# A change to a kernel

A Trainium2 kernel in Tile. Each change is traced through the code before it is run; then its result is given, and at the end why.

## The inputs

From the reference program:

~~~python
kernel_name = 'mk_prb_d1_jaxref_r4_ea2a1b'
~~~

The reference program's inputs, by name, type and shape:

~~~text
L0_attn_u: float32 [1, 2048, 1024]
L0_attn_Lambda_ri: float32 [64, 2]
L0_attn_p_ri: float32 [64, 2]
L0_attn_q_ri: float32 [64, 2]
L0_attn_Vc_ri: float32 [64, 64, 2]
L0_attn_Ct_ri: float32 [1, 64, 2]
L0_attn_Bp: float32 [64, 1]
L0_attn_D: float32 [1]
L0_attn_log_step: float32 [1]
L0_ffn_gate_Wq: int32 [2752, 512]
L0_ffn_up_Wq: int32 [2752, 512]
L0_ffn_down_Wq: int32 [1024, 1376]
L0_ffn_gate_scale: float32 [2752, 16]
L0_ffn_gate_zero: float32 [2752, 16]
L0_ffn_up_scale: float32 [2752, 16]
L0_ffn_up_zero: float32 [2752, 16]
L0_ffn_down_scale: float32 [1024, 43]
L0_ffn_down_zero: float32 [1024, 43]
~~~

## The kernel

This version passes the check below.

~~~python
import numpy as np
import concourse.bass as bass
from concourse import mybir
F16 = mybir.dt.float16
F32 = mybir.dt.float32
I32 = mybir.dt.int32
AF = mybir.ActivationFunctionType
ALU = mybir.AluOpType
PSUM = bass.MemoryType.PSUM
DRAM = bass.MemoryType.DRAM
P = 128
T = 2048
H = 1024
INTER = 2752
NPAIR = 10
NJ = 21
N_GRAN = 2 * NJ + 1 + 2 * NPAIR + 2
G_MIX = 2 * NJ
G_WD = G_MIX + 1
S4_AT = 8
BEHIND = {4: 13, 8: (1, 1, 5)}
WD_AT = (4, 5, 6, 7, 12, 13, 14, 15, 16, 17)
XS_AT = range(10, 16)
XS_ORDER = (0, 1, 3, 4, 5, 7)
G_WP = G_WD + 2 * NPAIR
XS = 64.0
WS = 1024.0
HS = 4.0
KS = 64.0
EPS = 1e-5
OFF = np.array([64 * b + 2 * (31 - r) + n for b in range(2) for n in range(2) for r in range(32)])
PROD = {1: (0, 3), 2: (1, 1), 3: (6, 0), 4: (3, 6), 5: (2, 2), 6: (5, 5), 7: (4, 4)}
GROUPS = [(0, 4), (4, 7), (7, 10)]
class Engine:
    def __init__(self, tc, engine):
        self.tc, self.engine, self.pin, self.last = tc, engine, False, None
    def __getattr__(self, name):
        method = getattr(self.engine, name)
        def issue(*args, **kw):
            if not self.pin:
                return method(*args, **kw)
            if self.last is None:
                self.last = method(*args, **kw)
            else:
                with self.tc.issue_after(self.last.ins):
                    self.last = method(*args, **kw)
            return self.last
        return issue
def build(nc, tc, x, xp, raw_d, sz_d, par_d, vct_d, tab_d, csrow_d, out):
    from contextlib import ExitStack
    es = ExitStack()
    with es:
        pool = lambda name, **k: es.enter_context(tc.tile_pool(name=name, **k))
        dr = pool("dr", bufs=1, space=DRAM)
        cst = pool("cst", bufs=1)
        u8 = pool("u8", bufs=14)
        hp_ = pool("h", bufs=10)
        hfp = pool("hf", bufs=3)
        psp = pool("ps", bufs=8, space=PSUM)
        XSP = [[dr.tile([P, 2, 4, 512], F16, name=f"XSP{c}{f}") for f in range(4)] for c in range(2)]
        HSP = [dr.tile([7, P, NPAIR, 1024], F16, name=f"HSP{c}") for c in range(2)]
        HPL = [dr.tile([P, 2, 3, 512], F16, name=f"HPL{c}") for c in range(2)]
        WDN = dr.tile([7, P, NPAIR, 1024], F16, name="WDN")
        WPN = dr.tile([P, 2, 2048], F16, name="WPN")
        KP = dr.tile([2, 1280], F16, name="KP")
        def htile(name):
            return hp_.tile([P, 512], F32, tag="h", name=name)
        def bank(name):
            return psp.tile([P, 512], F32, tag="ps", name=name)
        V, A = Engine(tc, nc.vector), Engine(tc, nc.scalar)
        SP, G, PE = Engine(tc, nc.sync), nc.gpsimd, nc.tensor
        warm = cst.tile([P, 1], F32, name="warm")
        G.memset(warm, 0.0)
        A.activation(warm, warm, AF.Silu)
        mhalf = cst.tile([P, 1], F32, name="mhalf")
        G.memset(mhalf, -0.5)
        xf = {}
        def xtile(cp, f):
            if (cp, f) not in xf:
                xf[cp, f] = u8.tile([P, 2, 4, 512], F16, tag="u8", name=f"x{cp}_{f}")
            return xf[cp, f]
        def split(dst, src):
            A.copy(dst[:, 0], src)
            V.tensor_tensor(dst[:, 1], src, dst[:, 0], ALU.subtract)
        def to_xt(cp, f, s, src):
            SP.dma_start_transpose(
                xtile(cp, f).rearrange("p a b c -> p (a b) c")[:, :, s * P : (s + 1) * P],
                src.rearrange("p a b -> p (a b)"),
            )
        def piece(name):
            return hfp.tile([P, 2, 2, 512], F16, tag="hf", name=name)
        xin = {}
        def fetch(*ts):
            for t in ts:
                xin[t] = u8.tile([P, 2048], F32, tag="u8", name=f"n{t}")
                SP.dma_start(xin[t][:, 0:1024], xp[t * P : (t + 1) * P, :])
        rs, los = {}, {}
        def norm_stat(t):
            st = cst.tile([P, 2, 6], F32, tag="st", bufs=3, name=f"st{t}")
            for i in range(2):
                V.bn_stats(st[:, i, :], xin[t][:, 512 * i : 512 * i + 512])
            mv = cst.tile([P, 2], F32, tag="mv", bufs=3, name=f"mv{t}")
            V.bn_aggr(mv, st)
            r = rs[t] = cst.tile([P, 2], F32, tag="rs", bufs=3, name=f"rs{t}")
            G.tensor_scalar(r[:, 0:1], mv[:, 1:2], EPS, XS**-2, ALU.add, ALU.mult)
            G.tensor_tensor(r[:, 0:1], r[:, 0:1], mhalf, ALU.pow)
            G.tensor_scalar(r[:, 1:2], mv[:, 0:1], r[:, 0:1], -1.0, ALU.mult, ALU.mult)
        def halves(t):
            pc = xin[t][:, 1024:2048].bitcast(F16).rearrange("p (a b c) -> p a b c", a=2, b=2)
            return xin[t][:, 0:1024].rearrange("p (a b) -> p a b", a=2), pc
        def norm_hi(t):
            xv, pc = halves(t)
            A.activation(xv, xv, AF.Identity, bias=rs[t][:, 1:2], scale=rs[t][:, 0:1])
            A.copy(pc[:, :, 0], xv)
        def norm_lo(t):
            xv, pc = halves(t)
            los[t] = V.tensor_tensor(pc[:, :, 1], xv, pc[:, :, 0], ALU.subtract)
            cp, c, s = t // 8, t // 4 % 2, t % 4
            for i in range(2):
                to_xt(cp, (3, 1, 7, 0)[2 * c + i], s, pc[:, i])
        def norm(t):
            norm_stat(t)
            norm_hi(t)
            norm_lo(t)
        def combine(cp):
            def hl(f, half):
                return [xtile(cp, f)[:, i, 2 * half : 2 * half + 2, :] for i in range(2)]
            sub, add = ALU.subtract, ALU.add
            a = [None, None]
            def into(half, f0, sign, f1, dst):
                h0, l0 = hl(f0, half)
                if f1 is None:
                    V.tensor_tensor(dst, h0, a[half], sub)
                    V.tensor_tensor(dst, dst, l0, add)
                else:
                    h1, l1 = hl(f1, half)
                    V.tensor_tensor(dst, h0, h1, sub)
                    V.tensor_tensor(dst, dst, l0, add)
                    V.tensor_tensor(dst, dst, l1, sub)
            def less(half, f):
                for part in hl(f, half):
                    V.tensor_tensor(a[half], a[half], part, sub)
            def hi(half, f, src):
                A.copy(hl(f, half)[0], src)
            def lo(half, f, src):
                h, l = hl(f, half)
                los[cp, half, f] = V.tensor_tensor(l, src, h, sub)
            for half in range(2):
                a[half] = (piece(f"ta{cp}{half}").rearrange("p a b c -> p (a b c)").bitcast(F32)
                           .rearrange("p (a b) -> p a b", a=2))
                into(half, 7, sub, 3, a[half])
                hi(half, 2, a[half])
                yield
            for half in range(2):
                lo(half, 2, a[half])
                into(half, 0, sub, None, a[half])
                hi(half, 5, a[half])
                yield
            c = [xtile(cp, 4).rearrange("p a b c -> p a (b c)").bitcast(F32)[:, :, 512 * half : 512 * half + 512]
                 for half in range(2)]
            for half in range(2):
                lo(half, 5, a[half])
                into(half, 1, sub, None, c[half])
                hi(half, 6, c[half])
                yield
            for half in range(2):
                less(half, 3)
                lo(half, 6, c[half])
                hi(half, 4, a[half])
                yield
            for half in range(2):
                lo(half, 4, a[half])
        ea = ExitStack()
        with ea:
            poola = lambda name, **k: ea.enter_context(tc.tile_pool(name=name, **k))
            wfp = poola("wf", bufs=4)
            natp = poola("nat", bufs=2)
            dqp = poola("dq", bufs=2)
            rawt = {}
            def load_raw(gi):
                raw = dqp.tile([P, 16, 32], I32, tag="raw", name=f"raw{gi}")
                ld = SP if gi < 4 or gi == G_MIX else G
                ld.dma_start(raw, raw_d[gi].rearrange("p (a b) -> p a b", a=16))
                sz = dqp.tile([P, 2, 16], F32, tag="sz", bufs=4, name=f"sz{gi}")
                ld.dma_start(sz, sz_d[gi])
                return raw, sz
            def unpack(gi):
                raw, sz = load_raw(gi) if gi not in rawt else rawt.pop(gi)
                w = dqp.tile([P, 7, 256], F32, tag="w", bufs=2, name=f"w{gi}")
                wv = w.rearrange("p a b -> p (a b)")[:, 0:1024]
                q = wv.bitcast(I32).rearrange("p (a b c) -> p a b c", a=16, b=2)
                V.tensor_scalar(q[:, :, 0, :], raw, 4, 15, ALU.logical_shift_right, ALU.bitwise_and)
                V.tensor_scalar(q[:, :, 1, :], raw, 15, None, ALU.bitwise_and)
                return w, sz
            def scale_v(w, sz):
                w3 = w.rearrange("p a b -> p (a b)")[:, 0:1024].rearrange("p (a b) -> p a b", a=16)
                bc = lambda k: sz[:, k].unsqueeze(2).to_broadcast([P, 16, 64])
                V.tensor_tensor(w3, w3.bitcast(I32), bc(1), ALU.subtract)
                V.scalar_tensor_tensor(w3, w3, WS, bc(0), ALU.mult, ALU.mult)
            def scale_a(gi, w, sz):
                wv = w.rearrange("p a b -> p (a b)")
                sc = dqp.tile([P, 2, 16], F32, tag="sc", name=f"sc{gi}")
                G.tensor_scalar(sc[:, 0], sz[:, 0], WS, None, ALU.mult)
                G.tensor_tensor(sz[:, 1], sz[:, 1], sc[:, 0], ALU.mult)
                G.tensor_scalar(sc[:, 1], sz[:, 1], -1.0, None, ALU.mult)
                for g in range(16):
                    A.activation(
                        wv[:, 64 * g : 64 * g + 64], wv[:, 64 * g : 64 * g + 64].bitcast(I32), AF.Identity,
                        bias=sc[:, 1, g : g + 1], scale=sc[:, 0, g : g + 1],
                    )
            def dequant(gi, on_act=True):
                w, sz = unpack(gi)
                if on_act:
                    scale_a(gi, w, sz)
                else:
                    scale_v(w, sz)
                return w
            def factors(gi, w, b_side):
                op = ALU.subtract if b_side else ALU.add
                V.tensor_tensor(w[:, 4], w[:, 0], w[:, 2], ALU.subtract)
                V.tensor_tensor(w[:, 2], w[:, 2], w[:, 3], op)
                if b_side:
                    V.tensor_tensor(w[:, 5], w[:, 0], w[:, 2], ALU.subtract)
                else:
                    V.tensor_tensor(w[:, 5], w[:, 2], w[:, 0], ALU.subtract)
                V.tensor_tensor(w[:, 6], w[:, 1], w[:, 5], ALU.subtract)
                nat = natp.tile([P, 7, 2, 256], F16, tag="nat", name=f"nat{gi}")
                split(nat.rearrange("p f a b -> p a f b"), w)
                return nat
            def plain_hi(gi, w):
                nat = natp.tile([P, 2, 1024], F16, tag="nat", name=f"natp{gi}")
                A.copy(nat[:, 0], w.rearrange("p a b -> p (a b)")[:, :1024])
                return nat
            def plain_lo(nat, w):
                V.tensor_tensor(nat[:, 1], w.rearrange("p a b -> p (a b)")[:, :1024], nat[:, 0], ALU.subtract)
            def plain_t(gi, nat):
                wf = wtile(gi)
                last[0] = SP.dma_start_transpose(wf[:, 0:16, :], nat.rearrange("p a b -> p (a b)"))
                return wf
            def mix_t(nat):
                for i in range(2):
                    SP.dma_start_transpose(wtile(i)[:, 16:24, :], nat[:, i])
            wft = {}
            def wtile(gi):
                if gi not in wft:
                    wft[gi] = wfp.tile([P, 28, P], F16, tag="wf", name=f"wf{gi}")
                return wft[gi]
            last = [None]
            def keep_x(cp, f):
                with tc.issue_after(last[0].ins):
                    SP.dma_start(XSP[cp][f], xf[cp, (3, 1, 7, 0)[f]])
            def load_w(j):
                r = []
                for gi in (2 * j, 2 * j + 1):
                    if gi in BEHIND:
                        with tc.issue_after(los[BEHIND[gi]].ins):
                            w, sz = unpack(gi)
                        scale_a(gi, w, sz)
                    else:
                        w = dequant(gi)
                    nat = factors(gi, w, False)
                    wf = wtile(gi)
                    last[0] = SP.dma_start_transpose(wf, nat.rearrange("p a b c -> p (a b c)"))
                    r.append(wf)
                return r
            def load_wd(p):
                for kq in range(2):
                    gi = G_WD + 2 * p + kq
                    nat = factors(gi, dequant(gi), True)
                    SP.dma_start(
                        WDN[:, :, p, 512 * kq : 512 * kq + 512].rearrange("f p c -> p f c"),
                        nat.rearrange("p f a b -> p f (a b)"),
                    )
            def load_wp(i):
                gi = G_WP + i
                w = dequant(gi)
                nat = plain_hi(gi, w)
                plain_lo(nat, w)
                SP.dma_start(WPN[:, i, :], nat.rearrange("p a b -> p (a b)"))
            PASS = ((0, 0), (0, 1), (1, 0))
            def plain(ps, w, cp, c, ts=slice(0, 512)):
                xt = [xtile(cp, f) for f in ((3, 1), (7, 0))[c]]
                for k in range(8):
                    for n, (wi, xi) in enumerate(PASS):
                        PE.matmul(ps[:, ts], w(k, wi), xt[k // 4][:, xi, k % 4, ts],
                                  start=(k == 0 and n == 0), stop=(k == 7 and n == 2))
            def mix(cp, c):
                ps = bank(f"mix{cp}{c}")
                plain(ps, lambda k, wi: wtile(wi)[:, 16 + k, :], cp, c)
                return ps
            def mix_h(cp, c, ps):
                hi = slice(64, 128)
                sa = htile(f"msa{cp}{c}")
                A.activation(sa[hi], ps[0:64], AF.Silu, scale=1.0 / (XS * WS))
                V.scalar_tensor_tensor(sa[hi], ps[hi], HS / (XS * WS), sa[hi], ALU.mult, ALU.mult)
                pc = htile(f"mpc{cp}{c}").bitcast(F16).rearrange("p (a b) -> p a b", a=2)
                A.copy(pc[hi, 0], sa[hi])
                V.tensor_tensor(pc[hi, 1], sa[hi], pc[hi, 0], ALU.subtract)
                SP.dma_start(HPL[cp][0:64, c, 2, :], pc[hi, 0])
                SP.dma_start(HPL[cp][64:128, c, 2, :], pc[hi, 1])
            slots = {}
            def gate_up(j, cp, wf):
                def prod(i, ps, start, stop):
                    fa, fb = PROD[i]
                    xt = xtile(cp, fb)
                    for kt in range(4):
                        for n, (wi, xi) in enumerate(PASS):
                            PE.matmul(
                                ps, wf[kt // 2][:, 4 * fa + 2 * wi + kt % 2, :], xt[:, xi, kt, :],
                                start=(start and kt == 0 and n == 0), stop=(stop and kt == 3 and n == 2),
                                skip_group_check=not start,
                            )
                nm = f"{j}_{cp}"
                isc = 1.0 / (XS * WS)
                bA, bB = bank("A" + nm), bank("B" + nm)
                prod(1, bA, True, True)
                u2 = htile("u2_" + nm)
                A.copy(u2, bA)
                prod(6, bB, True, True)
                V.tensor_tensor(u2, bB, u2, ALU.add)
                prod(2, bA, False, True)
                sa = htile("sa_" + nm)
                A.activation(sa, bA, AF.Silu, scale=isc)
                bC = bank("C" + nm)
                prod(7, bC, True, True)
                u3 = htile("u3_" + nm)
                V.tensor_tensor(u3, bC, u2, ALU.add)
                bD = bank("D" + nm)
                prod(5, bD, True, True)
                hb = htile("hb_" + nm)
                V.tensor_tensor(hb, bD, u3, ALU.add)
                prod(4, bC, False, True)
                ha = htile("ha_" + nm)
                V.tensor_tensor(ha, bC, u2, ALU.add)
                V.scalar_tensor_tensor(ha, ha, HS * isc, sa, ALU.mult, ALU.mult)
                prod(3, bD, False, True)
                V.tensor_tensor(u2, bD, u2, ALU.add)
                A.activation(u2, u2, AF.Silu, scale=isc)
                V.scalar_tensor_tensor(hb, hb, HS * isc, u2, ALU.mult, ALU.mult)
                finish_h(j, cp, ha, hb)
            def gate_up_plain(j, cp, c, wf, by_tile=False):
                nm = f"{j}_{cp}{c}"
                isc = 1.0 / (XS * WS)
                bg, bu = bank("g" + nm), bank("u" + nm)
                for ts in [slice(s * P, s * P + P) for s in range(4)] if by_tile else [slice(0, 512)]:
                    for m, ps in ((0, bg), (1, bu)):
                        plain(ps, lambda k, wi: wf[k % 4 // 2][:, 8 * wi + 4 * m + k // 4 * 2 + k % 2, :], cp, c, ts)
                h = htile("h_" + nm)
                A.activation(h, bg, AF.Silu, scale=isc)
                V.scalar_tensor_tensor(h, bu, HS * isc, h, ALU.mult, ALU.mult)
                return h
            def finish_h(j, cp, ha, hb):
                nm = f"{j}_{cp}"
                if j == NJ - 1:
                    pc = piece("hpl" + nm)
                    split(pc[:, 0], ha)
                    split(pc[:, 1], hb)
                    SP.dma_start(HPL[cp][:, :, 0:2, :], pc)
                    return
                if j % 2 == 0:
                    slots[cp] = (ha, hb)
                    return
                s0, s2 = slots.pop(cp)
                s1, s3 = ha, hb
                pr = j // 2
                def emit(f0, srcs):
                    pc = piece(f"hf{nm}_{f0}")
                    for i, s in enumerate(srcs):
                        split(pc[:, i], s)
                    n = len(srcs)
                    SP.dma_start(
                        HSP[cp][f0 : f0 + n, :, pr, :].rearrange("f p c -> p f c"),
                        pc[:, :n].rearrange("p f a b -> p f (a b)"),
                    )
                emit(0, (s0, s1))
                s4 = htile("s4_" + nm)
                V.tensor_tensor(s4, s0, s2, ALU.subtract)
                V.tensor_tensor(s2, s2, s3, ALU.add)
                V.tensor_tensor(s0, s2, s0, ALU.subtract)
                V.tensor_tensor(s1, s1, s0, ALU.subtract)
                emit(5, (s0, s1))
                emit(2, (s2, s3))
                emit(4, (s4,))
            s4p = cst.tile([P, 208], F32, name="s4p")
            sm, wx, cf, tmp = s4p[:, 0:32], s4p[:, 32:36], s4p[:, 36:44], s4p[:, 44:46]
            sv = s4p[:, 48:112].rearrange("p (a b) -> p a b", a=8)
            w12 = s4p[:, 112:208].rearrange("p (a b) -> p a b", a=12)
            sgn, ebase = sm[:, 26:27], sm[:, 27:28]
            def s4_coefficients():
                vct = dqp.tile([P, 512], F32, tag="raw", name="s4v")
                SP.dma_start(sm[:, 0:28], par_d)
                SP.dma_start(vct[0:64, 0:257], vct_d)
                G.tensor_scalar(sm[:, 30:31], sm[:, 25:26], -1.0, None, ALU.mult)
                G.tensor_tensor(sm[:, 31:32], ebase, sm[:, 30:31], ALU.pow)
                G.tensor_scalar(sm[:, 28:29], sm[:, 31:32], 2.0, None, ALU.mult)
                G.tensor_scalar(sm[:, 29:31], sm[:, 16:18], -1.0, None, ALU.mult)
                pb = bank("s4b")
                PE.matmul(pb[:, 0:1], vct[0:64, 0:128], vct[0:64, 256:257], start=True, stop=True)
                PE.matmul(pb[:, 1:2], vct[0:64, 128:256], vct[0:64, 256:257], start=True, stop=True)
                V.tensor_tensor(wx[:, 0:1], pb[:, 0:1], sgn, ALU.mult)
                V.tensor_tensor(wx[:, 1:2], sm[:, 22:23], sgn, ALU.mult)
                V.tensor_copy(wx[:, 2:3], pb[:, 1:2])
                V.tensor_copy(wx[:, 3:4], sm[:, 23:24])
                for a in range(2):
                    ur, ui = sm[:, 18 + 2 * a : 19 + 2 * a], sm[:, 19 + 2 * a : 20 + 2 * a]
                    V.tensor_scalar(tmp, wx[:, 2:4], ui, None, ALU.mult)
                    V.scalar_tensor_tensor(cf[:, 2 * a : 2 * a + 2], wx[:, 0:2], ur, tmp, ALU.mult, ALU.add)
                    V.tensor_scalar(tmp, wx[:, 0:2], ui, None, ALU.mult)
                    V.scalar_tensor_tensor(cf[:, 4 + 2 * a : 6 + 2 * a], wx[:, 2:4], ur, tmp, ALU.mult, ALU.subtract)
            def s4_cauchy(qt):
                work = natp.tile([P, 4, 256], F32, tag="nat", name=f"s4n{qt}")
                cs, sn, di, d2 = (work[:, i] for i in range(4))
                SP.dma_start(cs, csrow_d[0, 256 * qt : 256 * qt + 256].partition_broadcast(P))
                SP.dma_start(sn, csrow_d[1, 256 * qt : 256 * qt + 256].partition_broadcast(P))
                V.tensor_scalar(sn, sn, sm[:, 28:29], None, ALU.mult)
                V.scalar_tensor_tensor(di, cs, sm[:, 30:31], sn, ALU.mult, ALU.add)
                V.tensor_scalar(cs, cs, sm[:, 29:30], None, ALU.mult)
                V.tensor_tensor(d2, di, di, ALU.mult)
                V.tensor_tensor(sn, cs, cs, ALU.mult)
                V.tensor_tensor(d2, d2, sn, ALU.add)
                V.reciprocal(d2, d2)
                V.tensor_tensor(sn[0:64], cs[0:64], d2[0:64], ALU.mult)
                V.scalar_tensor_tensor(sn[64:128], di[64:128], -1.0, d2[64:128], ALU.mult, ALU.mult)
                rr = sn.rearrange("p (a b) -> p b a", b=8)
                ps = bank(f"s4s{qt}")
                rows = slice(32 * qt, 32 * qt + 32)
                for l1 in range(8):
                    PE.matmul(ps[rows, 8 * l1 : 8 * l1 + 8], rr[:, l1, :], cf, start=True, stop=True)
                V.tensor_copy(s4p[rows, 48:112], ps[rows, 0:64])
            def s4_kernel():
                big = dqp.tile([P, 1280], F32, tag="w", name="s4a")
                tab, tab2, z = big[:, 0:512], big[:, 512:784], big[:, 784:1168]
                SP.dma_start(tab, tab_d[0])
                SP.dma_start(tab2[0:8], tab_d[1, 0:8, 0:272])
                co, si = sm[:, 0:8], sm[:, 8:16]
                S = lambda i: sv[:, :, i]
                W = lambda i: w12[:, i, :]
                tt = V.tensor_tensor
                M, AD, SB = ALU.mult, ALU.add, ALU.subtract
                tt(W(0), S(1), S(2), M)
                tt(W(2), S(5), S(6), M)
                tt(W(0), W(0), W(2), SB)
                tt(W(1), S(1), S(6), M)
                tt(W(2), S(5), S(2), M)
                tt(W(1), W(1), W(2), AD)
                tt(W(0), W(0), co, M)
                tt(W(1), W(1), co, M)
                tt(W(3), S(3), co, M)
                V.tensor_scalar(W(3), W(3), 1.0, None, AD)
                tt(W(4), S(7), co, M)
                tt(W(5), W(3), W(3), M)
                tt(W(2), W(4), W(4), M)
                tt(W(5), W(5), W(2), AD)
                V.reciprocal(W(5), W(5))
                tt(W(6), W(0), W(3), M)
                tt(W(2), W(1), W(4), M)
                tt(W(6), W(6), W(2), AD)
                tt(W(6), W(6), W(5), M)
                tt(W(6), S(0), W(6), SB)
                tt(W(7), W(1), W(3), M)
                tt(W(2), W(0), W(4), M)
                tt(W(7), W(7), W(2), SB)
                tt(W(7), W(7), W(5), M)
                tt(W(7), S(4), W(7), SB)
                tt(W(8), W(6), co, M)
                tt(W(2), W(7), si, M)
                tt(W(8), W(8), W(2), SB)
                tt(W(9), W(7), co, M)
                tt(W(2), W(6), si, M)
                tt(W(9), W(9), W(2), AD)
                py = bank("s4y")
                pk = py[0:8, 256:384]
                PE.matmul(py[0:8, 0:256], W(8), tab[:, 0:256], start=True, stop=False)
                PE.matmul(py[0:8, 0:256], W(9), tab[:, 256:512], start=False, stop=True)
                tc_, ts_ = tab2[0:8, 0:128], tab2[0:8, 128:256]
                yr, yi = py[0:8, 0:128], py[0:8, 128:256]
                zt = z[0:8, 256:384]
                tt(z[0:8, 0:128], yr, tc_, M)
                tt(zt, yi, ts_, M)
                tt(z[0:8, 0:128], z[0:8, 0:128], zt, SB)
                tt(z[0:8, 128:256], yr, ts_, M)
                tt(zt, yi, tc_, M)
                tt(z[0:8, 128:256], z[0:8, 128:256], zt, AD)
                PE.matmul(pk, tab2[0:8, 256:264], z[0:8, 0:128], start=True, stop=False)
                PE.matmul(pk, tab2[0:8, 264:272], z[0:8, 128:256], start=False, stop=True)
                k = z[:, 256:384]
                V.tensor_copy(k[0:8], pk)
                V.scalar_tensor_tensor(k[0:1, 0:1], sm[0:1, 24:25], KS, k[0:1, 0:1], M, AD)
                kh = cst.tile([8, 2, P], F16, tag="s4kh", name="s4kh")
                split(kh, k[0:8])
                zr = cst.tile([2, P], F16, tag="s4zr", name="s4zr")
                G.memset(zr, 0.0)
                SP.dma_start(KP[:, 0:128], zr)
                SP.dma_start(KP[:, 128:1152].rearrange("a (b c) -> b a c", b=8), kh)
            V.pin = A.pin = SP.pin = True
            fetch(0)
            rawt[0] = load_raw(0)
            rawt[1] = load_raw(1)
            fetch(1, 2)
            rawt[G_MIX] = load_raw(G_MIX)
            fetch(3, 4)
            norm_stat(0)
            w0, s0 = unpack(0)
            w1, s1 = unpack(1)
            norm_hi(0)
            scale_v(w0, s0)
            scale_a(1, w1, s1)
            norm_lo(0)
            norm_stat(1)
            nat0 = plain_hi(0, w0)
            norm_hi(1)
            plain_lo(nat0, w0)
            wt = {0: [plain_t(0, nat0)]}
            norm_stat(2)
            norm_lo(1)
            nat1 = plain_hi(1, w1)
            norm_hi(2)
            plain_lo(nat1, w1)
            wt[0].append(plain_t(1, nat1))
            fetch(5)
            rawt[2] = load_raw(2)
            norm_stat(3)
            norm_lo(2)
            norm_hi(3)
            wq, sq = unpack(G_MIX)
            scale_a(G_MIX, wq, sq)
            fetch(6)
            rawt[3] = load_raw(3)
            norm_stat(4)
            norm_lo(3)
            norm_hi(4)
            norm_stat(5)
            natm = plain_hi(G_MIX, wq)
            norm_lo(4)
            plain_lo(natm, wq)
            mix_t(natm)
            fetch(7)
            w2, s2 = unpack(2)
            norm_hi(5)
            scale_a(2, w2, s2)
            w3, s3 = unpack(3)
            scale_v(w3, s3)
            norm_lo(5)
            nat3 = plain_hi(3, w3)
            plain_lo(nat3, w3)
            fetch(8)
            norm_stat(6)
            norm_hi(6)
            nat2 = plain_hi(2, w2)
            plain_lo(nat2, w2)
            wt[1] = [plain_t(2, nat2), plain_t(3, nat3)]
            fetch(9)
            norm_stat(7)
            norm_lo(6)
            norm_hi(7)
            norm_lo(7)
            fetch(10, 11)
            norm_stat(8)
            V.pin = A.pin = SP.pin = False
            fetch(12)
            def pinned(on):
                V.pin = A.pin = on
            def norms(*steps):
                pinned(True)
                for st in steps:
                    {"S": norm_stat, "H": norm_hi, "L": norm_lo}[st[0]](int(st[1:]))
                pinned(False)
            def run(steps, n=99):
                pinned(True)
                for _ in range(n):
                    if next(steps, 0) == 0:
                        break
                pinned(False)
            h0a = gate_up_plain(0, 0, 0, wt[0], by_tile=True)
            mix_h(0, 0, mix(0, 0))
            h1a = gate_up_plain(1, 0, 0, wt[1])
            mix_h(0, 1, mix(0, 1))
            finish_h(0, 0, h0a, gate_up_plain(0, 0, 1, wt[0]))
            norms("H8", "S9", "L8", "H9", "S10", "L9", "H10", "S11", "L10", "H11", "S12", "L11")
            fetch(13)
            t0 = combine(0)
            xtile(0, 2), xtile(0, 5)
            norms("H12", "S13", "L12", "H13")
            fetch(14, 15)
            norms("L13")
            run(t0, 1)
            norms("S14")
            run(t0, 1)
            norms("H14", "S15", "H15", "L14")
            run(t0, 1)
            norms("L15")
            finish_h(1, 0, h1a, gate_up_plain(1, 0, 1, wt[1]))
            run(t0)
            keep_x(0, 2)
            mix_h(1, 0, mix(1, 0))
            h0b = gate_up_plain(0, 1, 0, wt[0])
            h1b = gate_up_plain(1, 1, 0, wt[1])
            wt[2] = load_w(2)
            wt[3] = load_w(3)
            mix_h(1, 1, mix(1, 1))
            finish_h(0, 1, h0b, gate_up_plain(0, 1, 1, wt[0]))
            h1c = gate_up_plain(1, 1, 1, wt[1])
            keep_x(1, 2)
            run(combine(1))
            finish_h(1, 1, h1b, h1c)
            gate_up(2, 0, wt[2])
            gate_up(3, 0, wt[3])
            for j in range(2, NJ):
                if 3 <= j < NJ - 1:
                    wt[j + 1] = load_w(j + 1)
                if j > 3:
                    gate_up(j, 0, wt[j])
                if j in WD_AT:
                    load_wd(WD_AT.index(j))
                gate_up(j, 1, wt[j])
                if j == NJ - 2:
                    load_wp(0)
                    load_wp(1)
                if j in XS_AT:
                    keep_x(*divmod(XS_ORDER[j - XS_AT[0]], 4))
                if j == S4_AT:
                    s4_coefficients()
                elif S4_AT < j < S4_AT + 5:
                    s4_cauchy(j - S4_AT - 1)
                elif j == S4_AT + 5:
                    s4_kernel()
        bp = pool("b", bufs=1)
        band = bp.tile([P, 2, 1024], F16, name="band")
        for b in range(2):
            for n in range(2):
                p0 = 64 * b + 32 * n
                base = KP[:, 128 - 64 * b - 62 - n :]
                src = bass.AP(base.tensor, base.offset, [[2, 32], [base.ap[0][0], 2], [1, 1024]])
                SP.dma_start(band[p0 : p0 + 32], src)
        wp = bp.tile([P, 2, 2, 1024], F16, name="wp")
        SP.dma_start_transpose(
            wp.rearrange("p a b (c d) -> p (a b c) d", d=P), WPN.rearrange("p a b -> p (a b)")
        )
        osc = 1.0 / (HS * WS)
        def add_split(dst, srcs, op):
            (h0, l0), (h1, l1) = srcs
            n = dst.shape[2]
            t = htile("t")[:, 0:n]
            V.tensor_tensor(t, h0, h1, op)
            V.tensor_tensor(t, t, l0, ALU.add)
            V.tensor_tensor(t, t, l1, op)
            V.tensor_copy(dst[:, 0], t)
            V.tensor_tensor(dst[:, 1], t, dst[:, 0], ALU.subtract)
        diff = bp.tile([P, 2, 768], F16, name="diff")
        for d0, a0, b0 in ((0, 128, 384), (384, 640, 384)):
            a, b = ([band[:, i, c : c + 384] for i in range(2)] for c in (a0, b0))
            add_split(diff[:, :, d0 : d0 + 384], (a, b), ALU.subtract)
        def load_conv(cp):
            hpl = bp.tile([P, 2, 3, 512], F16, tag="hpl", bufs=1, name=f"hpl{cp}")
            SP.dma_start(hpl, HPL[cp])
            xc = []
            for c in range(2):
                for kh in range(2):
                    xt = bp.tile([P, 2, 4, 512], F16, tag="xc", bufs=4, name=f"xc{cp}{c}{kh}")
                    SP.dma_start(xt, XSP[cp][2 * c + kh])
                    xc.append(xt)
            for c in range(2):
                xs = hfp.tile([P, 2, 2, 512], F16, tag="hf", name=f"xs{cp}{c}")
                for k in range(2):
                    a, b = ([xc[2 * c][:, i, m, :] for i in range(2)] for m in (k, k + 2))
                    add_split(xs[:, :, k, :], (a, b), ALU.add)
                xc.append(xs)
            return hpl, xc
        def load_factor(cp, i):
            fa, fb = PROD[i]
            wd, hh = [], []
            for g0, g1 in GROUPS:
                n = g1 - g0
                w = u8.tile([P, n, 2, 2, 256], F16, tag="u8", name=f"wd{cp}_{i}_{g0}")
                SP.dma_start_transpose(
                    w.rearrange("p n a b (c d) -> p (n a b c) d", d=P),
                    WDN[fb, :, g0:g1, :].rearrange("p n c -> p (n c)"),
                )
                wd.append(w)
                h = u8.tile([P, n, 2, 512], F16, tag="u8", name=f"hd{cp}_{i}_{g0}")
                SP.dma_start(h.rearrange("p n a b -> p n (a b)"), HSP[cp][fa, :, g0:g1, :])
                hh.append(h)
            return wd, hh
        PASS = ((0, 0), (0, 1), (1, 0))
        SEQ = (1, 2, 6, 7, 4, 5, 3)
        REST = {2: (0, 0), 4: (1, 0), 5: (1, 1), 3: (0, 1)}
        def product(ps, wd, hh, q, stop):
            for gi, (g0, g1) in enumerate(GROUPS):
                for n in range(g1 - g0):
                    for k, (hi, wi) in enumerate(PASS):
                        PE.matmul(
                            ps.rearrange("p (a b) -> p a b", a=2),
                            hh[gi][:, n, hi, q * P : (q + 1) * P], wd[gi][:, n, :, wi, :],
                            start=(g0 + n == 0 and k == 0), stop=(stop and g1 == NPAIR and n == g1 - g0 - 1 and k == 2),
                        )
        def rest(ps, hpl, xc, c, hh, q):
            again = (c, hh) == REST[5]
            ts = slice(q * P, (q + 1) * P)
            cols = slice(512 * hh, 512 * hh + 512)
            for hi, wi in PASS:
                PE.matmul(ps, hpl[:, c, hi, ts], wp[:, 0, wi, cols], start=False, stop=False, skip_group_check=again)
            PE.matmul(ps, hpl[:, c, 2, ts], wp[:, 1, 0, cols], start=False, stop=False, skip_group_check=again)
            PE.matmul(ps, hpl[0:64, c, 2, ts], wp[0:64, 1, 1, cols], start=False, stop=False, skip_group_check=again)
            if hh:
                xt = xc[2 * c]
                for k in range(2):
                    for xi, bi in PASS:
                        PE.matmul(ps[:, 0:256], xt[:, xi, k + 2, ts], diff[:, bi, P - P * k : P - P * k + 256],
                                  start=False, stop=False, skip_group_check=again)
                for k in range(2):
                    for xi, bi in PASS:
                        PE.matmul(ps[:, 256:512], xt[:, xi, k, ts], diff[:, bi, 512 - P * k : 768 - P * k],
                                  start=False, stop=False, skip_group_check=again)
            xt = xc[2 * c + hh]
            for k in range(4):
                for n, (xi, bi) in enumerate(PASS):
                    PE.matmul(ps[:, P * k : 512], xt[:, xi, k, ts], band[:, bi, 0 : 512 - P * k],
                              start=False, stop=(k == 3 and n == 2), skip_group_check=again)
        def common(xs, name, q):
            pc = bank(name)
            for k in range(2):
                for n, (xi, bi) in enumerate(PASS):
                    PE.matmul(pc[:, 0:256], xs[:, xi, k, q * P : (q + 1) * P], band[:, bi, 512 - P * k : 768 - P * k],
                              start=(k == 0 and n == 0), stop=(k == 1 and n == 2))
            return pc
        def finish(ps, u, cp, c, hh, q, pc=None):
            t0 = 1024 * cp + 512 * c + P * q
            cols = slice(512 * hh, 512 * hh + 512)
            o = htile(f"o{cp}{c}{hh}{q}")
            SP.dma_start(o, x[t0 : t0 + P, cols])
            if hh:
                uv = u.rearrange("p (a b) -> p a b", a=2)
                V.tensor_tensor(uv, uv, pc[:, 0:256].unsqueeze(1).to_broadcast([P, 2, 256]), ALU.add)
            V.scalar_tensor_tensor(o, u, osc, o, ALU.mult, ALU.add)
            V.scalar_tensor_tensor(o, ps, osc, o, ALU.mult, ALU.add)
            SP.dma_start(out[t0 : t0 + P, cols], o)
        for cp in range(2):
            u2, u3 = {}, {}
            hpl = xc = None
            for i in SEQ:
                wd, hh = load_factor(cp, i)
                if i == 1:
                    hpl, xc = load_conv(cp)
                banks = {}
                for q in range(4):
                    if i == 3:
                        pc = common(xc[4], f"c{cp}0{q}", q)
                    ps = banks[q] = bank(f"o{cp}_{i}_{q}")
                    product(ps, wd, hh, q, i not in REST or i == 5)
                    if i in REST and i != 5:
                        rest(ps, hpl, xc, *REST[i], q)
                    if i == 1:
                        u2[q] = htile(f"v2_{cp}{q}")
                        A.copy(u2[q], ps)
                    elif i == 2:
                        finish(ps, u2[q], cp, 0, 0, q)
                    elif i == 6:
                        V.tensor_tensor(u2[q], ps, u2[q], ALU.add)
                    elif i == 7:
                        u3[q] = htile(f"v3_{cp}{q}")
                        V.tensor_tensor(u3[q], ps, u2[q], ALU.add)
                    elif i == 4:
                        finish(ps, u3[q], cp, 1, 0, q)
                    elif i == 5:
                        V.tensor_tensor(u2[q], ps, u2[q], ALU.add)
                    else:
                        finish(ps, u2[q], cp, 0, 1, q, pc)
                if i == 5:
                    for q in range(4):
                        rest(banks[q], hpl, xc, *REST[5], q)
                        finish(banks[q], u3[q], cp, 1, 1, q, common(xc[5], f"c{cp}1{q}", q))
def _blocks(a):
    n = a.shape[1] // P
    return a.reshape(a.shape[0], n, P)[:, :, OFF].reshape(a.shape[0], n * P)
def _packed(w):
    return w.reshape(w.shape[0], -1, 32)[:, :, ::-1]
def _granules(i):
    gq, uq, dq = (_packed(i[f"L0_ffn_{n}_Wq"]) for n in ("gate", "up", "down"))
    par = {n: (i[f"L0_ffn_{n}_scale"], i[f"L0_ffn_{n}_zero"]) for n in ("gate", "up", "down")}
    raw = np.empty((N_GRAN, P, 512), np.int32)
    sz = np.empty((N_GRAN, P, 2, 16), np.float32)
    def rows(n, q, r, kh, kq):
        g = slice(8 * kh + 4 * kq, 8 * kh + 4 * kq + 4)
        return q[r][:, g].reshape(P, 128), [a[r][:, g] for a in par[n]]
    for j in range(NJ):
        r = P * j + OFF
        for kq in range(2):
            b = [rows(n, q, r, kh, kq) for n, q in (("gate", gq), ("up", uq)) for kh in range(2)]
            raw[2 * j + kq] = np.concatenate([v[0] for v in b], 1)
            for k in range(2):
                sz[2 * j + kq, :, k] = np.concatenate([v[1][k] for v in b], 1)
    r = P * NJ + OFF[:64]
    raw[G_MIX] = np.concatenate([gq[r], uq[r]]).reshape(P, 512)
    for k in range(2):
        sz[G_MIX, :, k] = np.concatenate([par["gate"][k][r], par["up"][k][r]])
    for p in range(NPAIR):
        for kq in range(2):
            for s, (odd, hh) in enumerate(((1, 1), (1, 0), (0, 1), (0, 0))):
                for m in range(2):
                    r = P * (4 * hh + 2 * kq + m) + np.arange(P)
                    g = slice(4 * p + 2 * odd, 4 * p + 2 * odd + 2)
                    gi, c = G_WD + 2 * p + kq, 2 * s + m
                    raw[gi, :, 64 * c : 64 * c + 64] = dq[r][:, g].reshape(P, 64)
                    for k in range(2):
                        sz[gi, :, k, 2 * c : 2 * c + 2] = par["down"][k][r][:, g]
    for t, g in enumerate(((40, 41), (42, 42))):
        g = list(g)
        for hb in range(8):
            r = P * hb + np.arange(P)
            raw[G_WP + t, :, 64 * hb : 64 * hb + 64] = dq[r][:, g].reshape(P, 64)
            for k in range(2):
                sz[G_WP + t, :, k, 2 * hb : 2 * hb + 2] = par["down"][k][r][:, g]
    return raw, sz
def _tables():
    l = np.arange(H)
    csrow = np.stack([np.cos(np.pi * l / H), np.sin(np.pi * l / H)])
    a = np.arange(P)
    th = 2 * np.pi * np.outer(a, a) / P
    c, s = np.cos(th), np.sin(th)
    tab = np.zeros((2, P, 512))
    tab[0] = np.concatenate([c, s, -s, c], 1)
    tw = 2 * np.pi * np.outer(np.arange(8), a) / H
    d8 = 2 * np.pi * np.outer(np.arange(8), np.arange(8)) / 8
    tab[1, :8, :272] = np.concatenate(
        [np.cos(tw), np.sin(tw), np.cos(d8) * KS / H, -np.sin(d8) * KS / H], 1)
    small = np.zeros((P, 18))
    phi = np.pi * (np.arange(8)[None] + 8 * a[:, None]) / H
    small[:, 0:8], small[:, 8:16] = np.cos(phi), np.sin(phi)
    small[:64, 16], small[64:, 16] = 1, -1
    small[:, 17] = np.e
    return [v.astype(np.float32) for v in (csrow, tab, small)]
def kernel(**inputs):
    import concourse.bacc as _bacc
    import concourse.tile as _tile
    from concourse.bass_utils import run_bass_kernel_spmd as _run
    i = {k: np.asarray(v) for k, v in inputs.items()}
    x = i["L0_attn_u"].reshape(T, H)
    lam, p, q, vc = (i[f"L0_attn_{n}_ri"] for n in ("Lambda", "p", "q", "Vc"))
    ct = i["L0_attn_Ct_ri"].reshape(64, 2)
    both = lambda a: np.concatenate([a, a])
    raw, sz = _granules(i)
    csrow, tab, small = _tables()
    vr, vi = vc[..., 0].T, vc[..., 1].T
    wvec = np.stack([np.concatenate([p[:, 0], p[:, 1]]), np.concatenate([p[:, 1], p[:, 0]])], 1)
    dls = np.broadcast_to(np.concatenate([i["L0_attn_D"], i["L0_attn_log_step"]]), (P, 2))
    arrays = {
        "x": x,
        "xp": _blocks(x),
        "raw": raw,
        "sz": sz,
        "par": np.concatenate([small[:, 0:16], both(lam), both(np.concatenate([ct, q], 1)), wvec, dls, small[:, 16:18]], 1),
        "vct": np.concatenate([vr, vi, vi, vr, i["L0_attn_Bp"]], 1),
        "tab": tab,
        "csrow": csrow,
    }
    arrays = {k: np.ascontiguousarray(v) for k, v in arrays.items()}
    nc = _bacc.Bacc("TRN2", target_bir_lowering=False, num_devices=1)
    args = [
        nc.dram_tensor(f"in_{k}", a.shape, mybir.dt.from_np(a.dtype), kind="ExternalInput").ap()
        for k, a in arrays.items()
    ]
    out = nc.dram_tensor("out", (T, H), F32, kind="ExternalOutput").ap()
    with _tile.TileContext(nc, schedule_with_timeline_sim=True) as tc:
        build(nc, tc, *args, out)
    r = _run(nc, [{f"in_{k}": a for k, a in arrays.items()}], core_ids=[0])
    return r.results[0]["out"].reshape(1, T, H)
~~~

## The check

Each version is built for the chip and then run in the instruction-level simulator with its race detector on. The run must end, and the outputs must be finite and agree with the reference within bounds. A version can fail by a data race, a semaphore race, a deadlock, NaN or inf, wrong values, a read of memory that it has not written, or a refusal by the build. The simulator fills memory that was never written with NaN and refuses most reads of bytes that still belong to an earlier tile. Tile gives a tile its slot at its first write; tiles of one tag take their slots in the order in which the code first writes them, while other ready work may be reordered; a deadlock over slots is found when the kernel is built.

## Change 1, to the kernel above

~~~diff
--- before.py
+++ after.py
@@ -18,6 +18,8 @@
 G_MIX = 2 * NJ
 G_WD = G_MIX + 1
 S4_AT = 8
+N0, N1 = 55, 4
+FETCH = {g: 8 for g in range(4, 10)}
 BEHIND = {4: 13, 8: (1, 1, 5)}
 WD_AT = (4, 5, 6, 7, 12, 13, 14, 15, 16, 17)
 XS_AT = range(10, 16)
@@ -104,7 +106,7 @@
             r = rs[t] = cst.tile([P, 2], F32, tag="rs", bufs=3, name=f"rs{t}")
             G.tensor_scalar(r[:, 0:1], mv[:, 1:2], EPS, XS**-2, ALU.add, ALU.mult)
             G.tensor_tensor(r[:, 0:1], r[:, 0:1], mhalf, ALU.pow)
-            G.tensor_scalar(r[:, 1:2], mv[:, 0:1], r[:, 0:1], -1.0, ALU.mult, ALU.mult)
+            rs[t, 0] = G.tensor_scalar(r[:, 1:2], mv[:, 0:1], r[:, 0:1], -1.0, ALU.mult, ALU.mult)
         def halves(t):
             pc = xin[t][:, 1024:2048].bitcast(F16).rearrange("p (a b c) -> p a b c", a=2, b=2)
             return xin[t][:, 0:1024].rearrange("p (a b) -> p a b", a=2), pc
@@ -185,6 +187,9 @@
                 ld.dma_start(sz, sz_d[gi])
                 return raw, sz
             def unpack(gi):
+                if gi in FETCH:
+                    with tc.issue_after(rs[FETCH[gi], 0].ins):
+                        rawt[gi] = load_raw(gi)
                 raw, sz = load_raw(gi) if gi not in rawt else rawt.pop(gi)
                 w = dqp.tile([P, 7, 256], F32, tag="w", bufs=2, name=f"w{gi}")
                 wv = w.rearrange("p a b -> p (a b)")[:, 0:1024]
@@ -197,13 +202,15 @@
                 bc = lambda k: sz[:, k].unsqueeze(2).to_broadcast([P, 16, 64])
                 V.tensor_tensor(w3, w3.bitcast(I32), bc(1), ALU.subtract)
                 V.scalar_tensor_tensor(w3, w3, WS, bc(0), ALU.mult, ALU.mult)
-            def scale_a(gi, w, sz):
-                wv = w.rearrange("p a b -> p (a b)")
+            def scale_c(gi, sz):
                 sc = dqp.tile([P, 2, 16], F32, tag="sc", name=f"sc{gi}")
                 G.tensor_scalar(sc[:, 0], sz[:, 0], WS, None, ALU.mult)
                 G.tensor_tensor(sz[:, 1], sz[:, 1], sc[:, 0], ALU.mult)
                 G.tensor_scalar(sc[:, 1], sz[:, 1], -1.0, None, ALU.mult)
-                for g in range(16):
+                return sc
+            def scale_a(w, sc, groups=range(16)):
+                wv = w.rearrange("p a b -> p (a b)")
+                for g in groups:
                     A.activation(
                         wv[:, 64 * g : 64 * g + 64], wv[:, 64 * g : 64 * g + 64].bitcast(I32), AF.Identity,
                         bias=sc[:, 1, g : g + 1], scale=sc[:, 0, g : g + 1],
@@ -211,7 +218,7 @@
             def dequant(gi, on_act=True):
                 w, sz = unpack(gi)
                 if on_act:
-                    scale_a(gi, w, sz)
+                    scale_a(w, scale_c(gi, sz))
                 else:
                     scale_v(w, sz)
                 return w
@@ -255,7 +262,7 @@
                     if gi in BEHIND:
                         with tc.issue_after(los[BEHIND[gi]].ins):
                             w, sz = unpack(gi)
-                        scale_a(gi, w, sz)
+                        scale_a(w, scale_c(gi, sz))
                     else:
                         w = dequant(gi)
                     nat = factors(gi, w, False)
@@ -343,6 +350,8 @@
                 isc = 1.0 / (XS * WS)
                 bg, bu = bank("g" + nm), bank("u" + nm)
                 for ts in [slice(s * P, s * P + P) for s in range(4)] if by_tile else [slice(0, 512)]:
+                    if by_tile and ts.start:
+                        idle(N1)
                     for m, ps in ((0, bg), (1, bu)):
                         plain(ps, lambda k, wi: wf[k % 4 // 2][:, 8 * wi + 4 * m + k // 4 * 2 + k % 2, :], cp, c, ts)
                 h = htile("h_" + nm)
@@ -492,70 +501,82 @@
                 G.memset(zr, 0.0)
                 SP.dma_start(KP[:, 0:128], zr)
                 SP.dma_start(KP[:, 128:1152].rearrange("a (b c) -> b a c", b=8), kh)
+            zero = cst.tile([P, 512], F16, name="zero")
+            G.memset(zero, 0.0)
+            pz = bank("zero")
+            def idle(n):
+                for _ in range(n):
+                    PE.matmul(pz, zero[:, 0:P], zero, start=True, stop=True)
+            idle(N0)
             V.pin = A.pin = SP.pin = True
             fetch(0)
             rawt[0] = load_raw(0)
             rawt[1] = load_raw(1)
             fetch(1, 2)
             rawt[G_MIX] = load_raw(G_MIX)
-            fetch(3, 4)
+            fetch(3)
+            rawt[2] = load_raw(2)
+            fetch(4)
             norm_stat(0)
             w0, s0 = unpack(0)
             w1, s1 = unpack(1)
             norm_hi(0)
             scale_v(w0, s0)
-            scale_a(1, w1, s1)
             norm_lo(0)
+            nat0 = plain_hi(0, w0)
+            scale_v(w1, s1)
             norm_stat(1)
-            nat0 = plain_hi(0, w0)
-            norm_hi(1)
             plain_lo(nat0, w0)
             wt = {0: [plain_t(0, nat0)]}
+            nat1 = plain_hi(1, w1)
             norm_stat(2)
-            norm_lo(1)
-            nat1 = plain_hi(1, w1)
-            norm_hi(2)
+            norm_hi(1)
             plain_lo(nat1, w1)
             wt[0].append(plain_t(1, nat1))
             fetch(5)
-            rawt[2] = load_raw(2)
+            wq, sq = unpack(G_MIX)
+            cq = scale_c(G_MIX, sq)
+            rawt[3] = load_raw(3)
+            norm_lo(1)
+            norm_hi(2)
             norm_stat(3)
+            scale_a(wq, cq, range(6))
+            norm_hi(3)
+            scale_a(wq, cq, range(6, 16))
             norm_lo(2)
-            norm_hi(3)
-            wq, sq = unpack(G_MIX)
-            scale_a(G_MIX, wq, sq)
             fetch(6)
-            rawt[3] = load_raw(3)
-            norm_stat(4)
+            w2, s2 = unpack(2)
+            scale_v(w2, s2)
             norm_lo(3)
-            norm_hi(4)
-            norm_stat(5)
+            fetch(7)
             natm = plain_hi(G_MIX, wq)
-            norm_lo(4)
+            nat2 = plain_hi(2, w2)
+            w3, s3 = unpack(3)
             plain_lo(natm, wq)
             mix_t(natm)
-            fetch(7)
-            w2, s2 = unpack(2)
+            scale_v(w3, s3)
+            plain_lo(nat2, w2)
+            wt[1] = [plain_t(2, nat2)]
+            norm_stat(4)
+            nat3 = plain_hi(3, w3)
+            norm_hi(4)
+            plain_lo(nat3, w3)
+            wt[1].append(plain_t(3, nat3))
+            norm_stat(5)
             norm_hi(5)
-            scale_a(2, w2, s2)
-            w3, s3 = unpack(3)
-            scale_v(w3, s3)
-            norm_lo(5)
-            nat3 = plain_hi(3, w3)
-            plain_lo(nat3, w3)
+            norm_lo(4)
             fetch(8)
             norm_stat(6)
             norm_hi(6)
-            nat2 = plain_hi(2, w2)
-            plain_lo(nat2, w2)
-            wt[1] = [plain_t(2, nat2), plain_t(3, nat3)]
+            norm_lo(5)
             fetch(9)
             norm_stat(7)
+            norm_hi(7)
             norm_lo(6)
-            norm_hi(7)
+            fetch(10)
             norm_lo(7)
-            fetch(10, 11)
             norm_stat(8)
+            fetch(11)
             V.pin = A.pin = SP.pin = False
             fetch(12)
             def pinned(on):
~~~

### Trace

1. The diff, hunk by hunk.
- Constants: `N0, N1 = 55, 4` and `FETCH` mapping 4..9 to 8.
- `norm_stat`: the last Pool instruction is also stored as `rs[t, 0]`.
- `unpack`: for granules 4..9 the load is issued behind `rs[8, 0]`; tags `raw`, `sz`.
- `scale_a` is split into `scale_c` (Pool, tag `sc`) and `scale_a(w, sc, groups)`; `dequant` and `load_w` follow.
- `gate_up_plain`: `idle(N1)` for tiles s = 1..3 when `by_tile`.
- Prologue: new tile `zero` (`cst`), new bank `pz` (tag `ps`), `idle(N0)`, then a reordered pinned sequence touching tags `raw`, `sz`, `w`, `nat`, `wf`, `u8`, `rs`.

2. `rs[FETCH[gi], 0]`: is the key set in time? `norm_stat(8)` runs at the end of the prologue, and `load_w(2)`, the first user with gi = 4, comes after. The loads for gi 4..9 use `G`, and `rs[8, 0]` is a Pool instruction, so the edge lies within one engine. For gi = 4 and 8 the outer `issue_after(los[...])` concerns a Vector instruction and does not collide. Closed by `norm_stat(8)` in the prologue.

3. `scale_c`/`scale_a`: the same Pool and Scalar instructions as before. For the mix granule, `cq` is made once, `range(6)` and `range(6, 16)` together cover all 16 groups, and `sc` has two slots with one used in the prologue. Both ranges are issued before `plain_hi(G_MIX, wq)`, so every column is scaled before the read.

4. `idle`: `zero` is written by `G.memset` before the first matmul, the stationary slice is [128,128] and the moving operand [128,512], so the output [128,512] fp32 is 2048 B, one bank. Each matmul has `start=True`, and nothing reads `pz`. `pz` holds one of 8 banks until the last `idle(N1)`; the overlapping `bg` and `bu` make 3. The function is defined before `gate_up_plain(0, 0, 0, ...)` is called. No bank shortage.

5. Does the extra 1024 B of `zero` fit? Per partition:
- `u8` 14 × 8192 = 114688; `h` 10 × 2048 = 20480; `hf` 3 × 4096 = 12288.
- `wf` 4 × 7168 = 28672; `nat` 2 × 7168 = 14336.
- `dq`: raw 4096, sz 512, w 14336, sc 256, so 19200.
- `cst` with 32 B padding: 32 + 32 + 192 + 96 + 96 + 832 + 512 + 256 = 2048, plus 1024 = 3072.

The total is 212736. The Trainium skill's SBUF page gives 224 KiB less 16 KiB of scratch, about 208 KiB = 212992. The sum fits, narrowly.

6. Loads on the pinned SP queue. `raw` has two slots: raw0, raw1, then the mix granule after `unpack(0)`, raw2 after `unpack(1)`, raw3 after `unpack(G_MIX)`. Does raw2 before `fetch(4)` block anything Vector needs for `unpack(1)`? Vector's first instructions are `norm_stat(0)`, `unpack(0)`, `unpack(1)`, needing only n0, raw0 and raw1, which are earlier on SP. For raw3, `unpack(G_MIX)` needs raw mix and w0's slot, both available by then. `sz3` is the fifth of four slots, and sz0 is released by `scale_v(w0, s0)`.

7. `u8` and `rs` order. The first 14 writes are n0..n4, x0_3, x0_1, n5, n6, n7, x0_7, x0_0, n8, n9. n10 takes a slot from an early `n` tile whose transposes come earlier on SP. `rs` has three slots; `norm_stat(4)` needs `norm_hi(1)`, already earlier on the Scalar engine. These hold.

8. Tag `w`, `bufs=2`, run by hand with `V.pin = True`.
- `unpack(0)` and `unpack(1)` take slots 0 and 1.
- w0's last readers are `plain_hi(0)` and `plain_lo(nat0, w0)`; w1's are `plain_hi(1)` and `plain_lo(nat1, w1)`. Both precede `unpack(G_MIX)`.
- `unpack(G_MIX)` puts `wq` into one slot, and `unpack(2)` puts `w2` into the other.
- Next in code: `natm = plain_hi(G_MIX, wq)`, `nat2 = plain_hi(2, w2)`, then `w3, s3 = unpack(3)`.

Which slot can w3 take? `wq` is still read by `plain_lo(natm, wq)`, the very next Vector line. `w2` is still read by `plain_lo(nat2, w2)`, after `scale_v(w3, s3)`. Neither tile is released before `unpack(3)`, because a release depends on all accessors.

9. Could Vector run `plain_lo(natm, wq)` ahead of `unpack(3)`? The wrapper chains each pinned call: `with self.tc.issue_after(self.last.ins): self.last = method(*args, **kw)`. Both `tensor_scalar` calls of `unpack(3)` go through `V`, and so does the subtract in `plain_lo`; hence the subtract has an edge behind `unpack(3)`. `V.pin` becomes False only after `norm_stat(8)` and `fetch(11)`. The cycle is: `unpack(3)` waits for a `w` slot, the slot waits for `plain_lo(natm, wq)` or `plain_lo(nat2, w2)`, and both wait behind `unpack(3)`.

10. Does the old order confirm this count? There, `plain_lo(natm, wq)` stood before `unpack(2)`, so at `unpack(3)` only `w2` was live and one slot was free. The new order moves the unpack ahead of the read that frees it. The `bufs=2` in `unpack` is unchanged context.

11. Tag `nat`: natm and nat2 take the slots of nat0 and nat1, whose transposes are earlier on SP; nat3 follows `mix_t(natm)`. No second cycle there.

12. Weighing: the space sum is tight but fits, and the idle matmuls and the `FETCH` edges are sound. The cycle on tag `w` holds on every schedule, since the Vector order is fixed by explicit edges. The build's slot scheduling is expected to find it: a deadlock at `unpack(3)`.

Verdict before the run: it deadlocks (chance of passing: 3 in 100).

### Result

The version deadlocked.

~~~text
DeadlockException: Deadlock detected!
Tile w3_306 (needed by I-307, InstTensorScalarPtr from kernel.py::48) is waiting for a slot of tag 'w' of pool 'dq' (bufs=2); all of that tag's slots are held by w2_292, w42_244.
If the tiles on a line above must be live at the same time, raise bufs= for their tag or give some of them another tag.
  line 884, in kernel: with _tile.TileContext(nc, schedule_with_timeline_sim=True) as tc:
~~~

## Trying a fix

Steps 8 and 9 found this fault: w3_306 is the tile of unpack(3), and w2_292 and w42_244 (w42 is wq, since G_MIX is 42) hold both dq slots. The wq read must precede unpack(3) in Vector's pinned order.

~~~diff
--- before.py
+++ after.py
@@ -552,6 +552,6 @@
             natm = plain_hi(G_MIX, wq)
             nat2 = plain_hi(2, w2)
+            plain_lo(natm, wq)
             w3, s3 = unpack(3)
-            plain_lo(natm, wq)
             mix_t(natm)
             scale_v(w3, s3)
~~~

With the swap, `plain_lo(natm, wq)` needs only `plain_hi(G_MIX, wq)` on Scalar, and its end frees one `w` slot while `w2` keeps the other. Tags `raw`, `nat`, `rs` and `u8` show no further cycle, and no tile grows. What remains is the narrow margin of step 5 and the `issue_after` nested inside another for granules 4 and 8. Chance of passing: 88 in 100.

The patched version passed the check.

The pass confirms that the swap cures the slot cycle; the patched version was not run on a chip. The patch adds no more order than needed, keeps every other line of the change, and gives up issuing `unpack(3)` ahead of the `wq` subtract. "The wq read must precede unpack(3)" is too strong: by the code, moving `plain_lo(nat2, w2)` ahead instead would also free a slot, an order not run.

## Why change 1 failed

A tile's slot is held until all accessors of that tile are done, and in a pinned stretch the wrapper's `with self.tc.issue_after(self.last.ins):` makes code order the engine's order. When every slot of its tag is held, a new tile therefore needs a holder whose accesses can all end without waiting for the new tile's first write; those on the same pinned engine must stand earlier in its order. Before the change, `plain_lo(natm, wq)` stood even before `unpack(2)`, which protected these lines.

On a chip. The build stops while the instructions are being ordered, so no program exists and nothing reaches a chip.

The trace in hindsight. Steps 8 and 9 decided it and hold, and step 10 correctly found the old order leaving one slot free. Step 3's "the same Pool and Scalar instructions as before" is true of the split of `scale_a` itself but false of the prologue, where granules 1 and 2 move from `scale_a` to `scale_v`, so their Pool and Scalar calls become Vector calls. That has no part in the deadlock.

The failing build stopped before the `idle` matmuls and the `FETCH` edges could run. The patched version contains both, along with the `zero` tile of step 5's tight sum, and it passes, so the verdicts of steps 2, 4 and 5 agree with that run. The trace named no second fault and the run showed none.

To carry over. When a reordering moves a tile's first write earlier in a pinned engine order, or another tile's last access later, count the tiles of the tag that are still live at that write. If they hold every slot, check that all accesses of one holder, on any engine, can end without waiting for that write.
